# A change to a kernel

A Trainium2 kernel in Tile. Each change is traced through the code before it is run; then its result is given, and at the end why.

## The inputs

The reference program's inputs, by name, type and shape:

~~~text
x: float32 [16, 1024, 256]
adj: int32 [1024, 1024]
L0_gnn_mlp1_w: float32 [256, 512]
L0_gnn_mlp1_b: float32 [512]
L0_gnn_mlp2_w: float32 [512, 256]
L0_gnn_mlp2_b: float32 [256]
L0_gnn_W_fc: float32 [512, 512]
L0_gnn_a_fc: float32 [1024, 1]
L0_gnn_W_hand: float32 [256, 256]
L0_gnn_a_hand: float32 [512, 1]
L1_gnn_W: float32 [256, 256]
L1_gnn_a: float32 [512, 1]
~~~

## The kernel

This version passes the check below. Parts that the changes do not touch are left out, as marked.

~~~python
from contextlib import ExitStack
import concourse.bass as bass
import concourse.tile as tile
from concourse import mybir
from concourse._compat import with_exitstack
from concourse.masks import make_identity
F32 = mybir.dt.float32
BF16 = mybir.dt.bfloat16
I32 = mybir.dt.int32
U8 = mybir.dt.uint8
AF = mybir.ActivationFunctionType
OP = mybir.AluOpType
# ... lines 13 to 15 left out
HALF = 512
BIG = 1.0e30
EPS = 1e-5
SLOPE_A = 0.2
SLOPE_B = 0.01
from functools import partial
# ... lines 22 to 25 left out
def fast_path(ctx: ExitStack, tc: tile.TileContext, alarm, x, adj, w1, b1, w2, b2, w_fc, a_fc,
              w_hand, a_hand, w_l1, a_l1, out):
    nc = tc.nc
    NB, N, F = x.shape
    H = w1.shape[1]
    NT = N // P
    FC = F // P
    HC = H // P
    NH = N // HALF
    TH = HALF // P
    R = H + 2
    K = H + 1
    const = ctx.enter_context(tc.tile_pool(name="const", bufs=1))
    big = ctx.enter_context(tc.tile_pool(name="big", bufs=1))
    work = ctx.enter_context(tc.tile_pool(name="work", bufs=2))
    small = ctx.enter_context(tc.tile_pool(name="small", bufs=3))
    psum = ctx.enter_context(tc.tile_pool(name="psum", bufs=1, space=PSUM))
    dram = ctx.enter_context(tc.tile_pool(name="dram", bufs=1, space=bass.MemoryType.DRAM))
    def mm_psum(name):
        return psum.tile([P, HALF], F32, tag="mm", name=name, bufs=4)
    def tr_psum(name):
        return psum.tile([P, HALF], F32, tag="tr", name=name, bufs=2)
    def bc_psum(name):
        return psum.tile([P, NH * HALF], F32, tag="bc", name=name, bufs=1)
# ... lines 50 to 64 left out
    nc.gpsimd.affine_select(out=upto, in_=upto, pattern=[[1, P]], compare_op=OP.is_ge, fill=0.0,
                            base=0, channel_multiplier=-1)
    after = const.tile([P, P], F32, name="after")
    nc.vector.tensor_scalar(after, upto, -1.0, 1.0, op0=OP.mult, op1=OP.add)
    w1_sb = const.tile([P, FC, H], F32, name="w1_sb")
# ... lines 70 to 72 left out
    b2_sb = const.tile([P, FC], F32, name="b2_sb")
# ... lines 74 to 76 left out
    def attention_weight(src, vec, kc, fo, parts, name):
        per = fo // parts
        extra = 2 // parts
        lo = 0 if parts == 2 else extra
        t = const.tile([P, kc, parts, per + extra], F32, name=name)
        for g in range(parts):
            nc.sync.dma_start(
                t[:, :, g, lo:lo + per],
# ... lines 85 to 87 left out
        for s in range(2):
            col = t[:, :, s, per] if parts == 2 else t[:, :, 0, s]
            for c in range(kc):
                acc = small.tile([P, 2], F32, tag="wacc", name="wacc")
                for g in range(parts):
                    junk = work.tile([P, HALF], F32, tag="e1", name="wjunk")
                    nc.vector.scalar_tensor_tensor(
                        junk[:, :per], t[:, c, g, lo:lo + per], 1.0,
# ... lines 96 to 105 left out
    wh_sb = attention_weight(w_hand, a_hand, FC, F, 1, "wh_sb")
    wl_sb = attention_weight(w_l1, a_l1, FC, F, 1, "wl_sb")
    ones = const.tile([P, 1], F32, name="ones")
    nc.vector.memset(ones, 1.0)
    b2_less = const.tile([P, FC], F32, name="b2_less")
    for c in range(FC):
# ... lines 112 to 119 left out
    zero = work.tile([1, K], F32, tag="carry", name="zero", bufs=2)
# ... lines 121 to 128 left out
    def build_masks(t):
# ... lines 130 to 147 left out
    scatter_steps = []
    PAIR = 2 * P
    NQ = N // PAIR
    ATT = 8
    def at(lo, hi, steps):
        for i, step in enumerate(steps):
            table.append((lo + (hi - lo) * i / len(steps), len(table), step))
# ... lines 155 to 164 left out
    class Norm:
# ... lines 166 to 176 left out
        def root(self, h):
            r = self.rstd[:, h * TH:(h + 1) * TH]
            nc.gpsimd.tensor_scalar_add(r, self.mv[:, h * TH:(h + 1) * TH, 1], EPS)
            nc.gpsimd.tensor_tensor(r, r, power[:, :TH], OP.pow)
        def turn(self, t):
            h, u = divmod(t, TH)
            if self.hT is None:
                self.hT = big.tile([P, FC, N], F32, tag="hT", name=f"hT{self.name}", bufs=2)
            if u == 0:
                self.ps = [tr_psum(f"nt{self.name}_{h}_{c}") for c in range(FC)]
# ... lines 187 to 189 left out
            for c in range(FC):
                nc.tensor.transpose(self.ps[c][:, u * P:(u + 1) * P], hn[:, c * P:(c + 1) * P],
                                    ident)
            if u == TH - 1:
                for c in range(FC):
                    nc.scalar.activation(self.hT[:, c, h * HALF:(h + 1) * HALF], self.ps[c],
                                         AF.Relu)
        def stats_steps(self, h):
            return [partial(self.stats, t) for t in tiles(h)] + [partial(self.root, h)]
        def turn_steps(self, h):
            return [partial(self.turn, t) for t in tiles(h)]
    def half(h):
        return slice(h * TH, (h + 1) * TH)
    def tiles(h):
        return range(h * TH, (h + 1) * TH)
    class Masked:
# ... lines 206 to 210 left out
        def project(self, t):
# ... lines 212 to 217 left out
            for c in range(FC):
                nc.tensor.matmul(ps[:, :2 + F], lhsT=hT[:, c, t * P:(t + 1) * P],
                                 rhs=self.w_sb[:, c, 0, :], start=(c == 0), stop=(c == FC - 1))
            nc.scalar.copy(self.hm[:, t, :2 + F], ps[:, :2 + F])
        def extremes(self):
# ... lines 223 to 226 left out
        def vectors(self):
# ... lines 228 to 241 left out
            nc.scalar.activation(qwd[:, 0, :], g, AF.Exp, scale=slope - 1.0)
            nc.scalar.activation(qwd[:, 1, :], f2, AF.Exp, bias=top[:, 2:3], scale=1.0 - slope)
            nc.scalar.activation(qwd[:, 2, :], f2, AF.Exp, bias=top[:, 3:4], scale=slope)
            nc.vector.tensor_scalar_max(qwd[:, 1, :], qwd[:, 1, :], W_MIN)
            nc.vector.tensor_scalar_max(qwd[:, 2, :], qwd[:, 2, :], D_MIN)
        def row(self):
# ... lines 248 to 251 left out
        def scale(self, j):
            nc.scalar.activation(self.hm[:, j, 2:], self.hm[:, j, 2:], AF.Copy,
                                 scale=self.qwd[:, 2, j:j + 1])
# ... lines 255 to 261 left out
        def product(self, q, j):
# ... lines 263 to 268 left out
    class Gnn0(Masked):
        def finish(self, t, o_nat):
# ... lines 271 to 276 left out
            nc.scalar.activation(pos, ps[:, :F], AF.Relu, scale=rec)
# ... lines 278 to 285 left out
    class Gnn1(Masked):
        def finish(self, t, xt, b):
# ... lines 288 to 291 left out
            nc.scalar.activation(r, ps[:, :F], AF.Relu, scale=rec)
            nc.vector.tensor_add(xt[:, t, :], xt[:, t, :], r)
        def store(self, h, xt, b):
            nc.sync.dma_start(out[b, h * HALF:(h + 1) * HALF, :].rearrange("(t p) f -> p t f", p=P),
                              xt[:, h * TH:(h + 1) * TH, :])
    class Dense:
# ... lines 298 to 304 left out
        def mlp1(self, h, c, hT):
# ... lines 306 to 308 left out
            for kc in range(FC):
                nc.tensor.matmul(ps, lhsT=w1_sb[:, kc, c * P:(c + 1) * P],
                                 rhs=hT[:, kc, h * HALF:(h + 1) * HALF],
                                 start=(kc == 0), stop=(kc == FC - 1))
            nc.scalar.activation(self.resT[:, c, h * HALF:(h + 1) * HALF], ps, AF.Relu,
                                 bias=b1_sb[:, c:c + 1])
        def project(self, t, g):
# ... lines 316 to 327 left out
        def row(self):
# ... lines 329 to 343 left out
            self.ranks = small.tile([P, 3, NT], F32, tag="rank", name=f"rank_{b}")
            nc.gpsimd.memset(self.ranks[:, 0, :], 0.0)
            self.place = small.tile([P, NT], I32, tag="place", name=f"place_{b}")
        def rank(self, t):
            r2, rank = self.r2, self.ranks
            s = self.fs[:, 1, t:t + 1]
            junk = work.tile([P, N], U8, tag="junk", name=f"junk_{self.b}_{t}", bufs=1)
            if t:
                nc.vector.tensor_scalar(junk[:, :t * P], r2[:, :t * P], s, None, op0=OP.is_le,
                                        op1=OP.add, accum_out=rank[:, 0, t:t + 1])
            nc.vector.tensor_scalar(junk[:, t * P:], r2[:, t * P:], s, None, op0=OP.is_lt,
                                    op1=OP.add, accum_out=rank[:, 1, t:t + 1])
            nc.vector.scalar_tensor_tensor(junk[:, t * P:(t + 1) * P], r2[:, t * P:(t + 1) * P], s,
                                           after, op0=OP.is_equal, op1=OP.mult,
                                           accum_out=rank[:, 2, t:t + 1])
            nc.vector.scalar_tensor_tensor(self.place[:, t:t + 1], rank[:, 0, t:t + 1],
                                           rank[:, 1, t:t + 1], rank[:, 2, t:t + 1], op0=OP.add,
                                           op1=OP.add)
        def scatter(self, t):
# ... lines 363 to 366 left out
            if self.b >= 2:
                for reader in dense[self.b - 2].readers:
                    wait_for(made, reader, "the buffer is read")
            for other in self.writers:
                tc.declare_no_dep(made.ins, other.ins, query=mybir.DependencyQuery.ANY_SYNC,
                                  reason="distinct rows")
            self.writers.append(made)
        def query(self):
# ... lines 375 to 377 left out
            nc.scalar.activation(self.q, self.q, AF.Exp, scale=SLOPE_A - 1.0)
            self.signs = small.tile([P, NT], F32, tag="signs", name=f"signs_{self.b}")
        def sign(self, t):
# ... lines 381 to 384 left out
        def count(self):
# ... lines 386 to 388 left out
        def read_sorted(self):
            self.xs = big.tile([P, NT, R], F32, tag="seq", name=f"xs_{self.b}", bufs=2)
            rows = sorted_d[self.b % 2].rearrange("(p r) f -> p r f", p=P)
            for h in range(2):
                reader = nc.sync.dma_start(self.xs[:, half(h)], rows[:, half(h)])
# ... lines 394 to 396 left out
        def sums_begin(self):
# ... lines 398 to 402 left out
        def sums_weights(self, h):
            f2 = self.xs[:, half(h), K]
            nc.scalar.activation(self.bd[:, 1, half(h)], f2, AF.Exp, bias=self.top[:, 2:3],
                                 scale=SLOPE_A)
            nc.scalar.activation(self.bd[:, 0, half(h)], f2, AF.Exp, bias=self.top[:, 1:2],
                                 scale=1.0)
        def sum_before(self, r):
            xs, bd, tt = self.xs, self.bd, self.tt
            if r == 0:
                nc.vector.tensor_scalar(tt[:, 1, :], xs[:, 0, :K], bd[:, 1, 0:1], None, op0=OP.mult)
            else:
                nc.vector.scalar_tensor_tensor(tt[:, r + 1, :] if r + 1 < NT else self.all_t,
                                               xs[:, r, :K], bd[:, 1, r:r + 1], tt[:, r, :],
                                               op0=OP.mult, op1=OP.add)
        def write_before(self):
            nc.sync.dma_start(fine_d[self.b % 2][:N, :K].rearrange("(p r) f -> p r f", p=P),
                              self.tt)
        def sum_behind(self, r):
            xs, bd = self.xs, self.bd
            if r == NT - 1:
                nc.vector.tensor_scalar(xs[:, r, :K], xs[:, r, :K], bd[:, 0, r:r + 1], None,
                                        op0=OP.mult)
            else:
                nc.vector.scalar_tensor_tensor(xs[:, r, :K], xs[:, r, :K], bd[:, 0, r:r + 1],
                                               xs[:, r + 1, :K], op0=OP.mult, op1=OP.add)
        def write_behind(self):
            nc.sync.dma_start(fine_d[self.b % 2][:N, K:].rearrange("(p r) f -> p r f", p=P),
                              self.xs[:, :, :K])
        def carry(self, s):
            lhsT, total = ((upto, self.all_t), (after, self.xs[:, 0, :]))[s]
            carry = work.tile([P, K], F32, tag="carry", name=f"carry_{self.b}_{s}", bufs=2)
            for lo, n in ((0, F + 1), (F + 1, F)):
                ps = mm_psum(f"carry_{self.b}_{s}_{lo}")
                nc.tensor.matmul(ps[:, :n], lhsT=lhsT, rhs=total[:, lo:lo + n], start=True,
                                 stop=True)
                nc.scalar.copy(carry[:, lo:lo + n], ps[:, :n])
            coarse = coarse_d[self.b % 2]
            nc.sync.dma_start(coarse[:P, K:] if s else coarse[1:P + 1, :K], carry)
        def gather(self, h, coarse, u):
            if h not in self.got:
                self.got[h] = big.tile([P, TH, 2 * K], F32, tag="seq", name=f"got_{self.b}_{h}",
                                       bufs=2)
            t = h * TH + u
            nc.gpsimd.indirect_dma_start(
                out=self.got[h][:, u, :], out_offset=None,
                in_=(coarse_d if coarse else fine_d)[self.b % 2][:, :],
                in_offset=bass.IndirectOffsetOnAxis(ap=self.k[:, coarse, t:t + 1], axis=0),
                **({"compute_op": OP.add} if coarse else {}))
        def share(self, h):
            got = self.got[h]
            qh = self.q[:, h * TH:(h + 1) * TH]
            self.den = den = small.tile([P, 2, TH], F32, tag="den", name=f"den_{self.b}_{h}")
            nc.vector.tensor_mul(den[:, 0, :], got[:, :, F], qh)
            nc.vector.tensor_add(den[:, 0, :], den[:, 0, :], got[:, :, K + F])
            nc.vector.reciprocal(den[:, 0, :], den[:, 0, :])
            nc.vector.tensor_mul(den[:, 1, :], den[:, 0, :], qh)
        def mean(self, h, u):
            got, den, name = self.got[h], self.den, f"{self.b}_{h}_{u}"
            part = work.tile([P, K], F32, tag="part", name=f"part_{name}")
            nc.scalar.activation(part, got[:, u, :K], AF.Copy, scale=den[:, 1, u:u + 1])
            hp = self.hps[h, u] = work.tile([P, K], F32, tag="hp", name=f"hp_{name}", bufs=TH)
            nc.vector.scalar_tensor_tensor(hp, got[:, u, K:], den[:, 0, u:u + 1], part,
                                           op0=OP.mult, op1=OP.add)
        def merge(self, h, c):
            ps = tr_psum(f"hpT_{self.b}_{h}_{c}")
            lo = c * P + (c >= HC // 2)
            for u in range(TH):
                nc.tensor.transpose(ps[:, u * P:(u + 1) * P], self.hps[h, u][:, lo:lo + P], ident)
            e = work.tile([P, HALF], F32, tag="e2", name=f"e_{self.b}_{h}_{c}")
            nc.vector.tensor_scalar_min(e, ps, 0.0)
            nc.scalar.activation(e, e, AF.Exp)
            nc.scalar.activation(e, e, AF.Exp, bias=neg1)
            self.parts[h, c] = ps, e
        def merge_end(self, h, c):
            ps, e = self.parts.pop((h, c))
            dst = self.resT[:, c, h * HALF:(h + 1) * HALF]
            nc.vector.scalar_tensor_tensor(e, ps, 0.0, e, op0=OP.max, op1=OP.add)
            nc.gpsimd.tensor_add(dst, dst, e)
        def mlp2(self, h, c):
            if self.oT is None:
                self.oT = big.tile([P, FC, N], F32, tag="hT", name=f"oT_{self.b}", bufs=2)
            ps = mm_psum(f"m2_{self.b}_{h}_{c}")
            for kc in range(HC):
                nc.tensor.matmul(ps, lhsT=w2_sb[:, kc, c * P:(c + 1) * P],
                                 rhs=self.resT[:, kc, h * HALF:(h + 1) * HALF],
                                 start=(kc == 0), stop=(kc == HC - 1))
            nc.scalar.activation(self.oT[:, c, h * HALF:(h + 1) * HALF], ps, AF.Relu,
                                 bias=b2_less[:, c:c + 1])
        def natural(self, q):
            if self.o_nat is None:
                self.o_nat = big.tile([P, NT, F], F32, tag="onat", name=f"onat_{self.b}", bufs=1)
            ps = tr_psum(f"on_{self.b}_{q}")
            for u in range(2):
                for c in range(FC):
                    t = 2 * q + u
                    nc.tensor.transpose(ps[:, u * F + c * P:u * F + (c + 1) * P],
# ... lines 499 to 505 stand in the diff
    def load_first(b):
        xn[b] = load_x(b, "xn")
    def load_again(b):
        xs[b] = load_x(b, "x")
    for b in range(NB):
        dense[b] = Dense(b)
        norm1[b] = Norm(lambda b=b: xn[b], b, 0)
        norm2[b] = Norm(lambda b=b: xs[b], b, 1)
        gnn0[b] = Gnn0(lambda b=b: dense[b].oT, wh_sb, SLOPE_A, b, "a")
        gnn1[b] = Gnn1(lambda b=b: norm2[b].hT, wl_sb, SLOPE_B, b, "b")
    def each(f, *ranges):
        out = [()]
        for r in ranges:
            out = [o + (i,) for o in out for i in r]
# ... lines 520 to 623 stand in the diff
        masked_first(base, b)
        second_norm(base, b)
        masked_second(base + PERIOD, b)
        if b + 1 < NB:
            dense_begin(base, b + 1)
# ... lines 629 to 637 stand in the diff
    with tc.manual_schedule(engines={engine.PE, engine.DVE, engine.Activation, engine.SP}):
        for _, _, step in sorted(table, key=lambda entry: entry[:2]):
            traced = nc.cur_bb.bb.instructions
            n = len(traced)
            step()
            is_scatter = getattr(step, "func", None) in scatter_steps
            for ins in traced[n:]:
                if ins.engine != engine.Pool:
                    continue
                before = [] if last is None else [last]
                if is_scatter:
                    scatters.append(ins)
                else:
                    before, scatters, last = before + scatters, [], ins
                for other in before:
                    tc.add_manual_dep(ins, other.name,
                                      mybir.DependencyInfo(mybir.DependencyClass.NoSync,
                                                           mybir.DependencyReason.DATA),
                                      reason="order of GpSimd")
    nc.vector.tensor_scalar(trouble[:, 1:2], trouble[:, 1:2], SPREAD, None, op0=OP.is_gt)
    nc.vector.tensor_max(trouble[:, 0:1], trouble[:, 0:1], trouble[:, 1:2])
    all_ps = tr_psum("all_ps")
    row_broadcast(all_ps[:, :P], [trouble[:, 0:1]])
    nc.vector.tensor_reduce(trouble[:, 1:2], all_ps[:, :P], AX.X, OP.max)
    nc.vector.tensor_copy(alarm, trouble[0:1, 1:2])
@with_exitstack
def general_path(ctx: ExitStack, tc: tile.TileContext, x, adj, w1, b1, w2, b2, w_fc, a_fc,
                  w_hand, a_hand, w_l1, a_l1, out):
    nc = tc.nc
    NB, N, F = x.shape
    H = w1.shape[1]
    NT = N // P
    FC = F // P
    HC = H // P
    NH = N // HALF
    TH = HALF // P
    const = ctx.enter_context(tc.tile_pool(name="const", bufs=1))
    big = ctx.enter_context(tc.tile_pool(name="big", bufs=1))
    work = ctx.enter_context(tc.tile_pool(name="work", bufs=2))
    small = ctx.enter_context(tc.tile_pool(name="small", bufs=3))
    psum = ctx.enter_context(tc.tile_pool(name="psum", bufs=1, space=PSUM))
    def mm_psum(name):
        return psum.tile([P, HALF], F32, tag="mm", name=name, bufs=4)
    def tr_psum(name):
        return psum.tile([P, HALF], F32, tag="tr", name=name, bufs=2)
    def bc_psum(name):
        return psum.tile([P, NH, HALF], F32, tag="bc", name=name, bufs=1)
    def load_x(b):
        xt = big.tile([P, NT, F], F32, tag="x", name=f"x_{b}", bufs=2)
        nc.sync.dma_start(xt, x[b].rearrange("(t p) f -> p t f", p=P))
        return xt
    x_next = load_x(0)
    ident = const.tile([P, P], F32, name="ident")
    make_identity(nc, ident)
    ident16 = const.tile([P, P], BF16, name="ident16")
    nc.vector.tensor_copy(ident16, ident)
    ones = const.tile([P, 1], F32, name="ones")
    nc.vector.memset(ones, 1.0)
    power = const.tile([P, NT], F32, name="power")
    nc.vector.memset(power, -0.5)
    neg1 = const.tile([P, 1], F32, name="neg1")
    nc.vector.memset(neg1, -1.0)
    w1_sb = const.tile([P, FC, H], F32, name="w1_sb")
    nc.sync.dma_start(w1_sb, w1.rearrange("(c p) h -> p c h", p=P))
    b1_sb = const.tile([P, HC], F32, name="b1_sb")
    nc.sync.dma_start(b1_sb, b1.rearrange("(c p) -> p c", p=P))
    b2_sb = const.tile([P, FC], F32, name="b2_sb")
    nc.sync.dma_start(b2_sb, b2.rearrange("(c p) -> p c", p=P))
    def broadcast_rows(src, n):
        return bass.AP(tensor=src.tensor, offset=src.offset, ap=[[0, P], [1, n]])
    def attention_weight(src, vec, kc, fo, parts, first, name):
        per = fo // parts
        t = const.tile([P, kc, parts, per + first], F32, name=name)
        for g in range(parts):
            nc.sync.dma_start(
                t[:, :, g, first:],
                src[:, g * per:(g + 1) * per].rearrange("(c p) f -> p c f", p=P))
        a_bc = big.tile([P, 2, fo], F32, tag="hnat", name=name + "_a", bufs=1)
        nc.sync.dma_start(a_bc.rearrange("p s f -> p (s f)"), broadcast_rows(vec, 2 * fo))
        for s in range(2):
# ... lines 718 to 734 left out
    wh_sb = attention_weight(w_hand, a_hand, FC, F, 1, 2, "wh_sb")
    wl_sb = attention_weight(w_l1, a_l1, FC, F, 1, 2, "wl_sb")
# ... lines 737 to 739 left out
    def build_masks(t):
        for h in range(NH):
# ... lines 742 to 747 left out
            some = small.tile([P, 1], F32, tag="some", name="some")
# ... lines 749 to 758 left out
    def norm_transpose(xt, b, which):
# ... lines 760 to 767 left out
        hT = big.tile([P, FC, N], F32, tag="hT", name=f"hT{which}_{b}", bufs=2)
        for h in range(NH):
            ps = [tr_psum(f"nt{which}_{b}_{h}_{c}") for c in range(FC)]
            for u in range(TH):
                t = h * TH + u
# ... lines 773 to 775 left out
                for c in range(FC):
                    nc.tensor.transpose(ps[c][:, u * P:(u + 1) * P], hn[:, c * P:(c + 1) * P], ident)
            for c in range(FC):
# ... lines 779 to 786 left out
    def dense_attention(h_nat, b, resT):
# ... lines 788 to 796 left out
        nc.scalar.activation(bd[:, 0, :], f2, AF.Exp, bias=top[:, 1:2], scale=1.0)
        nc.scalar.activation(bd[:, 1, :], f2, AF.Exp, bias=top[:, 2:3], scale=SLOPE_A)
# ... lines 799 to 806 left out
        for h in range(NH):
            rows_ps = bc_psum(f"rows_{b}_{h}")
            row_broadcast(rows_ps[:, 0, :], cols(ac[:, 0, :], h * TH, TH))
            row_broadcast(rows_ps[:, 1, :], cols(ac[:, 1, :], h * TH, TH))
# ... lines 811 to 814 left out
            for j in range(NT):
                w = work.tile([P, HALF], F32, tag="w", name=f"wd_{b}_{h}_{j}")
                nc.scalar.activation(w, rows[:, 1, :], AF.Copy, scale=bd[:, 1, j:j + 1])
# ... lines 818 to 826 left out
            def products(c):
                accs[c] = mm_psum(f"acc_{b}_{h}_{c}")
                lo = 1 + (c % 2) * P
                for j in range(NT):
                    nc.tensor.matmul(accs[c], lhsT=h_nat[:, j, c // 2, lo:lo + P], rhs=att[j],
# ... lines 832 to 834 left out
            for u in range(TH):
                nc.tensor.matmul(sums[:, u:u + 1], lhsT=part[:, u * P:(u + 1) * P], rhs=ones,
                                 start=True, stop=True)
            rec = small.tile([P, TH], F32, tag="rec", name=f"rec_{b}_{h}")
            nc.vector.reciprocal(rec, sums[:, :TH])
# ... lines 840 to 855 left out
    def project(hT, w_sb, kc, name):
# ... lines 857 to 865 left out
    def masked_attention(hm, k, slope, name, finish):
# ... lines 867 to 890 left out
        for h in range(NH):
            rows_ps = bc_psum(f"rowsps_{name}_{h}")
            row_broadcast(rows_ps[:, 0, :], cols(uv[:, 0, :], h * TH, TH))
            row_broadcast(rows_ps[:, 1, :], cols(uv[:, 1, :], h * TH, TH))
# ... lines 895 to 907 left out
            for u in range(TH):
# ... lines 909 to 912 left out
                finish(h * TH + u, ps)
    def mlp1(hT, b):
        resT = big.tile([P, HC, N], F32, tag="resT", name=f"resT_{b}", bufs=1)
        for h in range(NH):
            for c in range(HC):
                ps = mm_psum(f"m1_{b}_{h}_{c}")
                for kc in range(FC):
                    nc.tensor.matmul(ps, lhsT=w1_sb[:, kc, c * P:(c + 1) * P],
                                     rhs=hT[:, kc, h * HALF:(h + 1) * HALF],
                                     start=(kc == 0), stop=(kc == FC - 1))
# ... lines 923 to 927 left out
    def project_fc(resT, h_nat, b, tiles):
        for t in tiles:
# ... lines 930 to 935 left out
    def mlp2(resT, b):
        oT = big.tile([P, FC, N], F32, tag="hT", name=f"oT_{b}", bufs=2)
        for h in range(NH):
            for c in range(FC):
# ... lines 940 to 946 left out
        hm = project(oT, wh_sb, FC, f"hm0_{b}")
        o_nat = big.tile([P, NT, F], F32, tag="onat", name=f"onat_{b}", bufs=1)
        for q in range(NT // 2):
            ps = tr_psum(f"on_{b}_{q}")
            for u in range(2):
                for c in range(FC):
# ... lines 953 to 958 left out
    def finish_gnn0(xt, o_nat, b):
        def finish(t, ps):
# ... lines 961 to 965 left out
            nc.scalar.activation(pos, ps[:, :F], AF.Relu, scale=rec)
# ... lines 967 to 972 left out
    def finish_gnn1(xt, b):
        def finish(t, ps):
# ... lines 975 to 977 left out
            nc.scalar.activation(r, ps[:, :F], AF.Relu, scale=rec)
            nc.gpsimd.tensor_add(xt[:, t, :], xt[:, t, :], r)
            if t % TH == TH - 1:
                t0 = t - TH + 1
# ... lines 982 to 987 left out
    for b in range(NB):
# ... lines 989 to 992 left out
        if b == 0:
            for t in range(NT):
                build_masks(t)
        hm, o_nat = mlp2(resT, b)
# ... lines 997 to 1002 left out
        hm = project(norm_transpose(xt, b, 1), wl_sb, FC, f"hm1_{b}")
# ... lines 1004 to 1032 left out
~~~

## The check

Each version is built for the chip and then run in the instruction-level simulator with its race detector on. The run must end, and the outputs must be finite and agree with the reference within bounds. A version can fail by a data race, a semaphore race, a deadlock, NaN or inf, wrong values, a read of memory that it has not written, or a refusal by the build. The simulator fills memory that was never written with NaN and refuses most reads of bytes that still belong to an earlier tile. Tile gives a tile its slot at its first write; tiles of one tag take their slots in the order in which the code first writes them, while other ready work may be reordered; a deadlock over slots is found when the kernel is built.

## Change 1, to the kernel above

~~~diff
--- before.py
+++ after.py
@@ -499,7 +499,7 @@
                                         self.oT[:, c, t * P:(t + 1) * P], ident)
             nc.scalar.activation(self.o_nat[:, 2 * q:2 * q + 2, :],
                                  ps.rearrange("p (u f) -> p u f", u=2), AF.Identity, bias=neg1)
-    PERIOD = 134.5
+    PERIOD = 136.0
     xn = {0: x_first}
     xs = {}
     norm1, norm2, dense, gnn0, gnn1 = {}, {}, {}, {}, {}
@@ -520,104 +520,110 @@
         return [partial(f, *o) for o in out]
     def first_norm(t0, b):
         n = norm1[b]
-        at(t0 - 26, t0 - 22, n.stats_steps(0))
-        at(t0 - 22, t0 - 18, n.stats_steps(1))
-        at(t0 - 9.5, t0 - 9.2, n.turn_steps(0))
-        at(t0 - 1.5, t0 - 0.5, n.turn_steps(1))
+        at(t0 - 30, t0 - 26, n.stats_steps(0))
+        at(t0 - 26, t0 - 22, n.stats_steps(1))
+        at(t0 - 6.5, t0 - 6.2, n.turn_steps(0))
+        at(t0 - 2.5, t0 - 2.2, n.turn_steps(1))
     def first_mlp(lo, hi, b):
         d = dense[b]
         at(lo, hi, [lambda h=h, c=c: d.mlp1(h, c, norm1[b].hT)
                     for h in range(NH) for c in range(HC)])
+    def dense_rows(spans, b):
+        steps = [partial(dense[b].project, t, 1) for t in range(NT)]
+        for lo, hi, n in spans:
+            at(lo, hi, steps[:n])
+            steps = steps[n:]
     def dense_begin(t0, b):
         d = dense[b]
-        at(t0 + 0, t0 + 14.4, [partial(d.project, t, 1) for t in range(NT)])
-        at(t0 + 14.6, t0 + 14.6, [d.row])
-        at(t0 + 15, t0 + 30, [partial(d.project, t, 0) for t in range(NT)])
-        at(t0 + 16.5, t0 + 32, each(d.rank, range(NT)))
+        at(t0 - 2, t0 - 2, [d.row])
+        at(t0 + 0, t0 + 15, [partial(d.project, t, 0) for t in range(NT)])
+        at(t0 + 0.5, t0 + 17, each(d.rank, range(NT)))
         scatter_steps.append(d.scatter)
-        at(t0 + 18, t0 + 33.5, each(scatter_steps[-1], range(NT)))
-        at(t0 + 33, t0 + 33, [d.query])
-        at(t0 + 36, t0 + 36, [d.read_sorted])
+        at(t0 + 2.1, t0 + 18.1, each(scatter_steps[-1], range(NT)))
+        at(t0 + 18, t0 + 18, [d.query])
+        at(t0 + 19, t0 + 19, [d.read_sorted])
     def dense_sums(t0, b):
         d = dense[b]
-        at(t0 + 33.6, t0 + 40, each(d.sign, range(TH)))
-        at(t0 + 36, t0 + 36, [d.sums_begin])
+        at(t0 + 20, t0 + 34, each(d.sign, range(NT)))
+        at(t0 + 19, t0 + 19, [d.sums_begin])
         for h in range(2):
-            at(t0 + 42 + 4 * h, t0 + 42 + 4 * h, [partial(d.sums_weights, h)])
-            at(t0 + 43 + 4 * h, t0 + 47 + 4 * h, each(d.sum_before, tiles(h)))
-        at(t0 + 51, t0 + 51, [d.write_before])
-        at(t0 + 51, t0 + 60, each(d.sum_behind, range(NT - 1, -1, -1)))
-        at(t0 + 60, t0 + 60, [d.write_behind])
-        at(t0 + 47, t0 + 60, each(d.sign, range(TH, NT)))
-        at(t0 + 65, t0 + 65, [d.count])
-        at(t0 + 68, t0 + 68, each(d.carry, range(2)))
+            at(t0 + 25 + 4 * h, t0 + 25 + 4 * h, [partial(d.sums_weights, h)])
+            at(t0 + 26 + 4 * h, t0 + 30 + 4 * h, each(d.sum_before, tiles(h)))
+        at(t0 + 34, t0 + 34, [d.write_before])
+        at(t0 + 34, t0 + 44, each(d.sum_behind, range(NT - 1, -1, -1)))
+        at(t0 + 44, t0 + 44, [d.write_behind])
+        at(t0 + 47, t0 + 47, [d.count])
+        at(t0 + 52, t0 + 52, each(d.carry, range(2)))
     def dense_end(t0, b):
         d, m = dense[b], gnn0[b]
         for h in range(NH):
-            at(t0 + 72 + 4 * h, t0 + 76 + 4 * h, each(d.gather, [h], [0], range(TH)))
-            at(t0 + 84 + 7 * h, t0 + 91 + 7 * h, each(d.gather, [h], [1], range(TH)))
-            lo = t0 + 96.5 + 9.2 * h
+            at(t0 + 58 + 4 * h, t0 + 62 + 4 * h, each(d.gather, [h], [0], range(TH)))
+            at(t0 + 70 + 7 * h, t0 + 77 + 7 * h, each(d.gather, [h], [1], range(TH)))
+            lo = t0 + 84 + 9.2 * h
             at(lo, lo, [partial(d.share, h)])
             at(lo + 0.1, lo + 3, each(d.mean, [h], range(TH)))
             at(lo + 3, lo + 11, each(d.merge, [h], range(HC)))
             at(lo + 5.5, lo + 13.5, each(d.merge_end, [h], range(HC)))
-        at(t0 + 111, t0 + 121.5, each(d.mlp2, range(NH), range(FC))[:3])
-        at(t0 + 121.5, t0 + 125, each(m.project, tiles(0)))
-        at(t0 + 125, t0 + 125, [partial(d.mlp2, NH - 1, FC - 1)])
-        at(t0 + 130, t0 + 133.5, each(m.project, tiles(1)))
-        at(t0 + 133.7, t0 + 133.7, [m.extremes])
+        at(t0 + 104, t0 + 114.5, each(d.mlp2, range(NH), range(FC))[:3])
+        at(t0 + 118, t0 + 121.5, each(m.project, tiles(0)))
+        at(t0 + 121.5, t0 + 121.5, [partial(d.mlp2, NH - 1, FC - 1)])
+        at(t0 + 130.5, t0 + 134, each(m.project, tiles(1)))
+        at(t0 + 135, t0 + 135, [m.extremes])
     def weights(m, q, lo, hi):
         at(lo, hi, each(m.weight, [q], range(NT)))
     def masked_first(t0, b):
         m, n = gnn0[b], norm2[b]
-        at(t0 + 1, t0 + 1, [m.vectors])
+        at(t0 + 1.9, t0 + 1.9, [m.vectors])
         at(t0 + 6, t0 + 6, [m.row])
         at(t0 + 6.5, t0 + 12, each(m.scale, range(NT)))
-        weights(m, 0, t0 + 7, t0 + 12)
-        at(t0 + 8, t0 + 8, [partial(load_again, b)])
-        at(t0 + 17, t0 + 29, each(dense[b].natural, range(NT // 2)))
-        at(t0 + 30, t0 + 58, each(m.product, range(NQ), range(NT)))
+        weights(m, 0, t0 + 8, t0 + 13)
+        at(t0 + 3, t0 + 3, [partial(load_again, b)])
+        at(t0 + 4, t0 + 15, each(dense[b].natural, range(NT // 2)))
+        at(t0 + 17, t0 + 45, each(m.product, range(NQ), range(NT)))
         for q in range(1, NQ):
-            weights(m, q, t0 + 33.2 if q == 1 else t0 + 24 + 7 * q, t0 + 31 + 7 * q)
+            weights(m, q, t0 + 11.5 + 7 * q, t0 + 18 + 7 * q)
         for t in range(NT):
-            lo = t0 + 37.2 + 7 * (t // 2) + 0.6 * (t % 2)
+            lo = t0 + 24.2 + 7 * (t // 2) + 0.6 * (t % 2)
             at(lo, lo, [lambda t=t: m.finish(t, dense[b].o_nat)])
             at(lo + 3.6, lo + 3.6, [lambda t=t: m.update(t, xs[b])])
             at(lo + 7, lo + 7, [partial(n.stats, t)])
         for h in range(NH):
-            at(t0 + 53 + 15 * h, t0 + 53 + 15 * h, [partial(n.root, h)])
+            at(t0 + 40 + 15 * h, t0 + 40 + 15 * h, [partial(n.root, h)])
     def second_norm(t0, b):
         n, m = norm2[b], gnn1[b]
-        at(t0 + 74.2, t0 + 74.3, n.turn_steps(0))
-        at(t0 + 86.2, t0 + 86.3, n.turn_steps(1))
-        at(t0 + 86.5, t0 + 93.5, each(m.project, range(NT)))
-        at(t0 + 94.5, t0 + 94.5, [m.extremes])
-        at(t0 + 96, t0 + 96, [m.vectors])
-        at(t0 + 100, t0 + 110, each(m.scale, range(NT)))
+        at(t0 + 61.2, t0 + 61.3, n.turn_steps(0))
+        at(t0 + 73.2, t0 + 73.3, n.turn_steps(1))
+        at(t0 + 73.5, t0 + 80.5, each(m.project, range(NT)))
+        at(t0 + 81.5, t0 + 81.5, [m.extremes])
+        at(t0 + 83, t0 + 83, [m.vectors])
+        at(t0 + 108, t0 + 130, each(m.scale, range(NT)))
     def masked_second(t0, b):
         m = gnn1[b]
-        at(t0 + 51.5, t0 + 51.5, [m.row])
-        at(t0 + 58, t0 + 86, each(m.product, range(NQ), range(NT)))
+        at(t0 + 38.5, t0 + 38.5, [m.row])
+        at(t0 + 45, t0 + 73, each(m.product, range(NQ), range(NT)))
         for q in range(NQ):
-            weights(m, q, t0 + 52.5 + 7 * q, t0 + 57.9 + 7 * q)
+            weights(m, q, t0 + 39.5 + 7 * q, t0 + 44.9 + 7 * q)
         for t in range(NT):
-            lo = t0 + 65.2 + 7 * (t // 2) + 0.6 * (t % 2)
+            lo = t0 + 52.2 + 7 * (t // 2) + 0.6 * (t % 2)
             at(lo, lo, [lambda t=t: m.finish(t, xs[b], b)])
         for h in range(NH):
-            at(t0 + 74 + 14 * h, t0 + 74 + 14 * h, [lambda h=h: m.store(h, xs[b], b)])
+            at(t0 + 61 + 14 * h, t0 + 61 + 14 * h, [lambda h=h: m.store(h, xs[b], b)])
     base = -1 * PERIOD
-    first_norm(base, 0)
-    first_mlp(base - 0.4, base - 0.4, 0)
+    first_norm(base - 18, 0)
+    first_mlp(base - 20, base - 20, 0)
+    dense_rows([(base - 19, base - 5, NT)], 0)
     dense_begin(base, 0)
-    at(base + 5, base + 5, [partial(load_first, 1)])
-    first_norm(base + 62, 1)
-    first_mlp(base + 62, base + 72, 1)
-    at(base + 0.2, base + 15, each(build_masks, range(TH)))
-    at(base + 34.5, base + 40, each(build_masks, range(TH, TH + 2)))
-    at(base + 62.2, base + 66, each(build_masks, range(TH + 2, NT)))
+    at(base - 15, base - 15, [partial(load_first, 1)])
+    first_norm(base + 48, 1)
+    first_mlp(base + 48, base + 62, 1)
+    at(base - 14.8, base - 0.5, each(build_masks, range(TH)))
+    at(base + 19.5, base + 25, each(build_masks, range(TH, TH + 2)))
+    at(base + 48.2, base + 52, each(build_masks, range(TH + 2, NT)))
     dense_sums(base, 0)
     dense_end(base, 0)
-    at(base + 70, base + 70, [partial(load_first, 2)])
+    at(base + 50, base + 50, [partial(load_first, 2)])
+    dense_rows([(base + 96, base + 104, 4), (base + 114.6, base + 118, 2),
+                (base + 125, base + 128, 2)], 1)
     first_norm(base + PERIOD, 2)
     for b in range(NB):
         base = b * PERIOD
@@ -629,9 +635,11 @@
             dense_sums(base, b + 1)
             dense_end(base, b + 1)
         if b + 2 < NB:
-            first_mlp(base + 94, base + 108, b + 2)
+            first_mlp(base + 81.6, base + 96, b + 2)
+            dense_rows([(base + 96.1, base + 103.5, 4), (base + 114.6, base + 118, 2),
+                        (base + 125, base + 128, 2)], b + 2)
         if b + 3 < NB:
-            at(base + 88.5, base + 88.5, [partial(load_first, b + 3)])
+            at(base + 75.5, base + 75.5, [partial(load_first, b + 3)])
             first_norm(base + PERIOD, b + 3)
     scatters, last = [], None
     engine = mybir.EngineType
~~~

### Trace

Step 1. The hunks in order.
- `PERIOD` goes from 134.5 to 136.0. Every periodic time moves.
- `first_norm`: stats at t0-30..-22, turns at -6.5 and -2.5. Tags "hT", "tr".
- New `dense_rows`: issues `d.project(t, 1)` in spans, ahead of `dense_begin`. It reads resT and uses PSUM and the Dense row buffers.
- `dense_begin`: row at -2, `project(t, 0)` at 0..15, rank, scatter, query and read_sorted earlier.
- `dense_sums`: all earlier. `carry` moves from 68 to 52; it touches tag "mm" and SBUF tag "carry".
- `dense_end`: gathers at 58 and 70, share/mean/merge at 84, mlp2 at 104. Tags "seq", "tr", "mm", "hT".
- `masked_first`, `second_norm`, `masked_second`: mostly 13 units earlier; gnn1 `scale` is spread over 108..130.
- Startup and loop: `first_mlp`, `load_first` and `dense_rows` are placed again.

Step 2. Startup order, base = -136. Does the MLP precede its operand? Turns of h=1 run at base-20.5 up to -20.275, and `first_mlp(base - 20, base - 20, 0)` follows. `dense_rows` spans base-19..-5, last step at -6.75, and `[d.row]` is at base-2. The new helper slices `steps[:n]` and spans 4+2+2 give exactly 8 = NT rows. Each row's g=1 part is issued once and before `row`. For b+2 the last span ends before base+128, and its row is at base+136-2 = base+134. Closed.

Step 3. Tag "hT", 2 slots. norm1's hT[b+2] lives -6.5..96 (mlp1 81.6..96). oT[b] lives from -32 until `natural` at 4..15. norm2's hT[b] lives 61.2..80.5. oT[b+1] starts at 104, norm1[b+3] at 129.5. At 61.2 oT[b] is gone, at 104 both others are gone, and at 129.5 only oT[b+1] is live. Never more than two; this tag is satisfied.

Step 4. Tag "seq", 2 slots. xs starts at 19, and its last reads are write_behind at 44 and carry at 52. got[0] starts at 58, got[1] at 62, the last mean is 93.2+0.1+2.9*3/4 = 95.475. The next xs comes at 155. The order holds. The buffer of `Dense.project` is in omitted lines; its first new write, at 96 or 96.1, falls after every mean, so even sharing this tag would fit.

Step 5. Does resT survive the earlier mlp1? mlp1(b+2) at 81.6..96 overlaps merge_end and mlp2 of b+1, to 121.5. The old times, 94..108 against mlp2 to 125, overlapped as well, so two tiles had to be live already. resT[b+3] starts at 217.6, after resT[b+1] is released.

Step 6. Attention weights, eight per q. gnn0 product(q,j) is at 17+7q+0.875j. weight(1,j) is at 18.5+0.8125j: for j=0 18.5 against 17 of product(0,0), for j=7 24.19 against 23.125. weight(3,7) is 38.19, before the gnn1 row at 38.5. gnn1 weight(0,7) is 44.225 against product(3,7) of gnn0 at 44.125. gnn1 weight(1,7) is 51.225 against 51.125. With eight slots each weight follows the product that frees its slot, and each product follows its weight. Closed by those numbers.

Step 7. Tag "mm", `bufs=4`. Who holds these banks? A masked product step (q,j) serves tiles 2q and 2q+1: the schedule has NQ = N/256 values of q, and the finishes are at `7 * (t // 2) + 0.6 * (t % 2)`. With F = 256 (`p (u f) -> p u f`, u=2 on a 512-wide tile), one accumulator with its sum column needs more than 256 fp32, so two do not fit one 512-wide bank. Two banks per q are needed. The allocation line in `product` is left out; tr has only two slots, which natural, merge and turn use, and bc is one tile used by the row broadcasts, so mm is the tag the count points to. The finish reads `ps[:, :F]` itself, so a pair stays held until its finish.

gnn1 in steady state: product(0,·) at 45..51.125, product(1,0) at 52.0, finish(0) at 52.2, finish(1) at 52.8. From 52.0 until 52.2, all four mm banks are held: pair q=0 awaits finishing and pair q=1 is open.

Step 8. What else takes mm in that interval? `at(t0 + 52, t0 + 52, each(d.carry, range(2)))` does. `carry` runs `ps = mm_psum(...)`, a matmul, then `nc.scalar.copy(carry[:, lo:lo + n], ps[:, :n])`, twice per s: four mm tiles. Do the bases coincide? masked_second is called with base+PERIOD for b; dense_sums with the next base for b+2. In iteration 1 both are at 136: gnn1[0] product(1,0) at 136+45+28*8/32 = 188.0 and dense[2] carry at 136+52 = 188.0. All values are exact in floating point. The tie is broken by `len(table)`; the product was entered in iteration 0, the carry in iteration 1, so the product goes first.

Step 9. Does the carry merely wait? The steps sit in `tc.manual_schedule` for PE, DVE, Activation and SP, so each of those keeps table order. The first carry matmul on PE needs a fifth mm slot, and the earliest slot to come free is tile 0 of q=0. Its reader is `nc.scalar.activation(r, ps[:, :F], AF.Relu, scale=rec)` in finish(0) at 188.2. On ScalarE that stands behind `nc.scalar.copy` of the carry, which needs the carry matmul. The matmul waits for the slot, the slot for the activation, the activation for the copy, and the copy for the matmul: a cycle. The table order that `tc.manual_schedule` keeps on Activation leaves no way around it.

Step 10. Did the former times have this? Product began at 58, boundaries 65, 72, 79; carry at 68 lay 3 after a boundary, with finishes at 65.2 and 65.8 done: two slots were free. The 13-unit shift would have given 55; the new 52 is on the boundary. Other mm users avoid the boundaries: dense project(·,0) ends before 15, gnn1 project starts at 73.5 after a last product at 72.125, and mlp1 starts at 81.6.

Step 11. Remaining places. gnn1 `scale` at 108..130 precedes its product at 136+45. `load_first(b+3)` at 75.5 follows norm1[b+2]'s last turn near -2.3. Gathers at 58 follow the fine writes at 34 and 44; the DRAM tiles carry those dependencies. No race shows. Iteration 1 with dense[2] exists, since `load_first, 2` is unconditional.

Step 12. The finding that ranks first is the slot cycle on tag "mm" at time 188, fixed by the order and so met on every schedule when the kernel is built. It rests on the omitted allocation in `product` being an mm pair, which bank sizes and counts support. The forecast is a deadlock.

Verdict before the run: it deadlocks (chance of passing: 20 in 100).

### Result

The version deadlocked.

~~~text
DeadlockException: Deadlock detected!
Tile carry_2_0_0_2861 (needed by I-2862, InstMatmult from kernel.py::436) is waiting for a slot of tag 'mm' of pool 'psum' (bufs=4); all of that tag's slots are held by ob_0_0_2791, ob_0_1_2793, ob_0_2_2856, ob_0_3_2858.
If the tiles on a line above must be live at the same time, raise bufs= for their tag or give some of them another tag.
  line 1037, in kernel: with tile.TileContext(nc) as tc:
~~~

## Trying a fix

Steps 7 to 9 found this: `carry_2_0_0` waits for tag 'mm' (bufs=4) while `ob_0_0` to `ob_0_3` hold all four slots. The repair must put `carry` after finish(1) at 52.8 and before product(2,0) at 59; 55 does, and still precedes the gathers at 58.

~~~diff
--- before.py
+++ after.py
@@ -554,5 +554,5 @@
         at(t0 + 44, t0 + 44, [d.write_behind])
         at(t0 + 47, t0 + 47, [d.count])
-        at(t0 + 52, t0 + 52, each(d.carry, range(2)))
+        at(t0 + 55, t0 + 55, each(d.carry, range(2)))
     def dense_end(t0, b):
         d, m = dense[b], gnn0[b]
~~~

At 55 the finishes of the first pair stand ahead on ScalarE, so only the open pair holds 'mm' and two slots come free; each carry copy frees its own tile for the next. The new place keeps the former distance of 3 after a boundary. `carry` still reads its `seq` tile before got[1] needs that slot at 62. The risk left is a second slot fault in left-out lines, hidden by the first; no printed tag shows one. Chance of passing: 83 in 100.

The patched version passed the check.

The run confirms that 55 ends the slot cycle; the patched version was not run on a chip. The patch cures the fault by order alone and gives up three units of the earlier `carry`. "must put `carry` after finish(1) at 52.8" is too strong: between gnn0's last finish at 45.8 and product(1,0) at 52.0 two slots are free as well by the printed steps, and `sum_behind` ends before 44. After finish(0) at 52.2 one slot is free, which is enough too, because each carry copy frees its tile for the next. Neither place was run.

## Why change 1 failed

Where all slots of a tag are held, the work that frees one must not stand, on an engine with a fixed order, behind work that waits, directly or through other work, for the new tile. The rule follows from `bufs=4` and from `tc.manual_schedule`, which names PE and Activation. Before the change, `carry` at 68 lay after the finishes at 65.2 and 65.8 and before the boundary at 72, so two slots were free.

On a chip. The build stops while the instructions are being ordered, so no program exists and nothing reaches a chip.

The trace in hindsight. The forecast of a deadlock was right, and steps 7 to 9 decided it. Step 7 inferred the accumulators' tag and pairing, because the allocation in `product` is left out; the message settles both.

Step 4 did not count the tile `tt`, whose allocation and tag are not printed, and step 10 took the tag of `project` without a printed line. The message does not settle those two, though the patched version builds and passes.

To carry over. When a hand-ordered schedule is shifted, list at each moved step the open tiles of every tag that it uses, ties in time included. Where no slot is free, check that the work which frees one does not stand, on an engine with a fixed order, behind work that needs the new tile.
